# A change to a kernel

A Trainium2 kernel in raw Bass. Each change is traced through the code before it is run; then its result is given, and at the end why.

## The inputs

The reference program's inputs, by name, type and shape:

~~~text
x: float32 [100000, 128]
src: int32 [50000]
dst: int32 [50000]
edge_attr_20: float32 [50000, 20]
edge_weight: float32 [50000]
L0_gnn_W_conv0: float32 [128, 128]
L0_gnn_b_conv0: float32 [128]
L0_gnn_W_lin0: float32 [128, 128]
L0_gnn_b_lin0: float32 [128]
L0_gnn_W_conv1: float32 [128, 128]
L0_gnn_b_conv1: float32 [128]
L0_gnn_W_lin1: float32 [128, 128]
L0_gnn_b_lin1: float32 [128]
L1_gnn_W_in2f: float32 [128, 128]
L1_gnn_b_in2f: float32 [128]
L1_gnn_W_f1: float32 [128, 20]
L1_gnn_b_f1: float32 [128]
L1_gnn_W_f2: float32 [128, 128]
L1_gnn_b_f2: float32 [128]
L1_gnn_W_o1: float32 [128, 128]
L1_gnn_b_o1: float32 [128]
L1_gnn_W_o2: float32 [128, 128]
L1_gnn_b_o2: float32 [128]
L2_gnn_W: float32 [128, 128]
L2_gnn_b: float32 [128]
~~~

## The kernel

This version passes the check below. Parts that the changes do not touch are left out, as marked.

~~~python
from contextlib import ExitStack, contextmanager
import numpy as np
import concourse.bass as bass
from concourse import mybir
FP32, I32, BF16, F16 = mybir.dt.float32, mybir.dt.int32, mybir.dt.bfloat16, mybir.dt.float16
ALU, ACT, AX = mybir.AluOpType, mybir.ActivationFunctionType, mybir.AxisListType
P = 128
N, D = 100000, 128
E, R = 50000, 20
W = D + 4
AUX = D
SPARES = 2 * P
# ... lines 13 to 19 left out
T = 4
STEPS = -(-N // (T * P))
B = 2
# ... lines 23 to 29 left out
class Chain:
    def __init__(self, eng, sem, per_round=None):
        self.eng, self.sem, self.per_round, self.base, self.k = eng, sem, per_round, 0, 0
    def round(self, i):
        self.base, self.k = i * self.per_round, 0
    def __call__(self, ins):
        ins.then_inc(self.sem, 1)
        self.k += 1
        self.eng.wait_ge(self.sem, self.base + self.k)
    def end(self):
        assert self.k == self.per_round, (self.k, self.per_round)
# ... lines 41 to 51 left out
class Kernel:
    def __init__(self, nc, ctx):
        self.nc, self.ctx, self.owned = nc, ctx, 0
    def sb(self, name, shape, dt=FP32):
        return self.ctx.enter_context(self.nc.sbuf_tensor(name, shape, dt))
# ... lines 57 to 61 left out
    def own(self, name, shape, dt=FP32):
        self.owned += 1
        return self.pass_ctx.enter_context(self.nc.sbuf_tensor(f"{name}_{self.owned}", shape, dt))
    def only(self, path):
        def part(program):
# ... lines 67 to 72 left out
    def lasting_sem(self, name):
        return self.ctx.enter_context(self.nc.semaphore(name))
# ... lines 75 to 84 left out
def load_constants(k, a):
# ... lines 86 to 88 left out
    rows = ["L0_gnn_b_conv0", "L0_gnn_b_lin0", "L0_gnn_b_conv1", "L0_gnn_b_lin1", "L1_gnn_b_in2f",
            "L1_gnn_b_f2", "L1_gnn_b_o1", "L1_gnn_b_o2", "L2_gnn_b"]
    k.ident, k.tri = k.sb("ident", [P, P]), k.sb("tri", [P, P])
    k.spare_i, k.spare = k.sb("spare_i", [P, 1], I32), k.sb("spare", [P, 1])
    k.eps, k.turn = k.sb("eps", [P, 1]), k.sb("turn", [P, 1])
    k.zeros = k.sb("zeros", [P, J, W])
    k.wt, k.bias = k.sb("wt", [P, len(mats), P]), k.sb("bias", [P, len(rows) + 2, D])
# ... lines 96 to 108 stand in the diff
    n_mats = len(mats)
    with nc.Block() as block:
        @block.sync
        def _(sp):
            for n, m in enumerate(mats):
                sp.dma_start(k.raw[:, n, :], a[m]).then_inc(s_load, 16)
            for n, m in enumerate(rows):
                sp.dma_start(k.bias[:, n, :], a[m].rearrange("(o n) -> o n", o=1).to_broadcast([P, D])).then_inc(s_load, 16)
# ... lines 117 to 122 left out
        def _(pool):
            pool.memset(k.ident[:, :], 0.0).then_inc(s_const, 1)
# ... lines 125 to 135 left out
        def _(pe):
            pe.wait_ge(s_const, 6)
            pe.wait_ge(s_load, 16 * (len(mats) + len(rows) + 5))
            for n in range(n_mats):
                if n:
                    pe.wait_ge(s_sum, n)
                nc.tensor.transpose(psw[:, 0, :], k.raw[:, n, :], k.ident[:, :]).then_inc(s_pe, 1)
            pe.wait_ge(s_sum, n_mats)
            nc.tensor.transpose(psw[0:R, 0, :], k.f1[:, :], k.ident[:, :]).then_inc(s_pe, 1)
        @block.vector
        def _(dve):
            for n in range(n_mats):
                dve.wait_ge(s_pe, n + 1)
                nc.vector.tensor_copy(k.wt[:, n, :], psw[:, 0, :]).then_inc(s_sum, 1)
            dve.wait_ge(s_pe, n_mats + 1)
            nc.vector.tensor_copy(k.f1_t[:, :], psw[0:R, 0, :]).then_inc(s_sum, 1)
            dve.wait_ge(s_load, 16 * (len(mats) + len(rows) + 5))
            nc.vector.tensor_tensor(k.conv_bias[:, :], parts[:, 0:1], parts[:, 1:2], ALU.add).then_inc(s_sum, 1)
            for n in (0, 1):
# ... lines 155 to 171 stand in the diff
    rest = N + SPARES - NG * G
    sp.dma_start(table[NG * G:N + SPARES, :].rearrange("(p j) w -> p j w", j=4), k.zeros[0:rest // 4, 0:4, :]).then_inc(sem, 16)
def clear_tables(k, tables):
    s_cleared = k.sem("s_cleared")
    with k.nc.Block() as block:
        @block.sync
        @k.only("general")
# ... lines 179 to 182 left out
def general_buffers(k):
    sb = k.own
    k.gidx, k.kidx, k.sidx = (sb(x, [P, J], I32) for x in ("gidx", "kidx", "sidx"))
    k.krow = sb("krow", [P, G], I32)
    k.wcol, k.kcol, k.dup, k.tgt = (sb(x, [P, J]) for x in ("wcol", "kcol", "dup", "tgt"))
# ... lines 188 to 190 left out
    k.same, k.junk = sb("same", [P, J, P]), sb("junk", [P, P])
    k.rows, k.msg, k.summed = (sb(x, [P, J, W]) for x in ("rows", "msg", "summed"))
    k.h_t, k.z, k.az, k.fw, k.res = (sb(x, [P, J, D]) for x in ("h_t", "z", "az", "fw", "res"))
def edge_pass(k, a, name, mode, table, sums, gather_by, add_by):
# ... lines 195 to 199 left out
    s_got, s_add = k.lasting_sem(f"{name}_got"), k.lasting_sem(f"{name}_add")
    s_chain, s_stat, s_std = k.sem(f"{name}_chain"), k.sem(f"{name}_stat"), k.sem(f"{name}_std")
    s_msg, s_sum, s_out = k.sem(f"{name}_msg"), k.sem(f"{name}_sum"), k.sem(f"{name}_out")
    s_free, s_preset = k.sem(f"{name}_free"), k.sem(f"{name}_preset")
# ... lines 204 to 210 left out
    with nc.Block() as block:
        @block.sync
        @k.only("general")
        def _(sp):
            def body(i, tail):
                parts = ETP if tail else P
                sp.wait_ge(s_free, i + 1)
                if tail:
                    sp.wait_ge(s_preset, 1)
# ... lines 220 to 222 left out
                sp.dma_start(k.krow[:, 0:parts * J], key_ap[bass.ds(i * G, parts * J)].rearrange("(o n) -> o n", o=1)
                             .to_broadcast([P, parts * J])).then_inc(s_idx, 16)
# ... lines 225 to 230 left out
        def _(pool):
            def body(i, tail):
                take(pool, s_gidx, 16)
                for j in range(J):
                    pool.indirect_dma_start(out=k.rows[:, j, 0:width], out_offset=None, in_=table,
                                            in_offset=bass.IndirectOffsetOnAxis(ap=k.gidx[:, j:j + 1], axis=0)).then_inc(s_got, 16)
# ... lines 237 to 319 left out
def node_pass(k, a, name, kind, table, out, sums, residual=None):
# ... lines 321 to 333 left out
    with nc.Block() as block:
# ... lines 335 to 351 left out
        def _(dve):
            v = nc.vector
            link = Chain(dve, s_chain, {"first": 2 * J + 5 + 3 + 3, "mid": 4, "linear": 3, "last": 2 * J + 6 + 4}[kind])
            def body(i, parts):
# ... lines 356 to 358 left out
                x, agg, o = k.rows[:, :, 0:D], k.summed[:, :, 0:D], k.msg[:, :, 0:D]
# ... lines 360 to 381 left out
                if kind != "last":
                    dve.wait_ge(s_mm, i + 1)
                    bias = {"first": k.B["L0_0"], "mid": k.B["L0_1"], "linear": k.B["L2_gnn_b"]}[kind]
# ... lines 385 to 389 left out
                elif kind == "linear":
                    link(v.tensor_copy(k.msg[:, :, D:W], k.rows[:, :, D:W]))
                    link(v.tensor_tensor(o, o, x, ALU.add))
                    v.tensor_copy(k.dup[:, :], k.rows[:, :, AUX]).then_inc(s_done, 1)
# ... lines 394 to 403 left out
        def _(act):
            s = nc.scalar
            def body(i, parts):
                act.wait_ge(s_stat, i + 1)
                s.activation(k.std[:, :], k.var[:, :], ACT.Sqrt, bias=k.eps[:, 0:1], scale=1.0 / D).then_inc(s_std, 1)
# ... lines 409 to 412 left out
        def _(pe):
            t = nc.tensor
            def body(i, parts):
                src = k.fw if kind in ("first", "mid") else k.summed
# ... lines 417 to 427 left out
                for j in range(J):
                    if kind in ("first", "mid"):
                        n = "01"[kind == "mid"]
                        t.matmul(k.ps_c[:, j, :], k.h_t[:, j, :], k.W[f"L0_gnn_W_lin{n}"], start=True, stop=False)
                        last = t.matmul(k.ps_c[:, j, :], k.az[:, j, :], k.W[f"L0_gnn_W_conv{n}"], start=False, stop=True)
                    else:
                        last = t.matmul(k.ps_c[:, j, :], k.az[:, j, :], k.W["L2_gnn_W"], start=True, stop=True)
                last.then_inc(s_mm, 1)
            if kind != "last":
                every_group(pe, body)
def filter_edges(k, a, name, table, early, sums):
    nc = k.nc
# ... lines 440 to 446 stand in the diff
    h, z, soft, ssp, fw = (sb(x, [P, 2, 2, D]) for x in ("h", "z", "soft", "ssp", "fw"))
    same = sb("same", [P, 2, 2, PAIR])
    msg, summed = sb("msg", [P, 2, 2, W]), sb("summed", [P, 4, 2, W])
# ... lines 450 to 459 stand in the diff
     s_ssp, s_second, s_fw, s_keys, s_msg, s_sums, s_link, s_preset, s_filled, s_soft, s_copied) = (
        k.sem(f"{name}_{x}") for x in (
            "chain", "var", "rstd", "scale", "h", "turned", "turned_sb", "first", "z", "hf", "lnz", "act",
            "ssp", "second", "fw", "keys", "msg", "sums", "link", "preset", "filled", "soft", "copied"))
    def pair(tile, s):
        return tile[:, s % 2, :, :]
    def bank(ps, s, at, n=PAIR):
        return ps[:, :, :].rearrange("p a b -> p (a b)")[:, 512 * (s % 2) + at:512 * (s % 2) + at + n]
    def uses(i, s, slots, n):
        return (i - s % slots) * (16 * n // slots) + 16 * n
    def known(i, least):
        return not isinstance(i, int) or i >= least
    def live(i):
        return not isinstance(i, int) or 0 <= i < pairs
    def every_round(eng, stages):
        def one(i, s):
            for n, stage in stages:
                if live(i - n):
                    stage(i - n, (s - n) % 4)
        for i in range(-4, 16):
            one(i, i % 4)
        with eng.Fori(4, pairs // 4 - 1) as u:
            for s in range(4):
                one(4 * u + s, s)
        for i in range(pairs - 4, pairs + 12):
            one(i, i % 4)
    with nc.Block() as block:
        @block.sync
        def _(sp):
            def radial(i, s):
                if known(i, 2):
                    sp.wait_ge(s_turned, i - 1)
                if isinstance(i, int) and i == pairs - 1:
                    lo = i * PAIR
                    sp.dma_start(rbf[0:E - lo, s % 2, 0, :], a["edge_attr_20"][lo:E, :]).then_inc(s_rbf[s % 2], 16)
                else:
                    sp.dma_start(pair(rbf, s), a["edge_attr_20"][bass.ds(i * PAIR, PAIR), :].rearrange("(q p) r -> p q r", p=P)).then_inc(s_rbf[s % 2], 16)
# ... lines 497 to 508 stand in the diff
                sp.dma_start(rows[:, s, 0, :], early[bass.ds(i * P, P), :]).then_inc(s_early[s], 16)
            every_round(sp, ((-2, early_rows), (0, radial), (5, keys)))
        @block.gpsimd
        def _(pool):
            def gather(i, s):
                if i >= 4:
                    pool.wait_ge(s_h, i - 3)
                pool.indirect_dma_start(out=rows[:, s, 1, :], out_offset=None, in_=table,
# ... lines 517 to 537 stand in the diff
                dve.wait_ge(s_early[s], uses(i, s, 4, 1))
                dve.wait_ge(s_got[s], uses(i, s, 4, 1))
                for q in range(2):
                    v.bn_stats(stats[:, o, q, :], rows[:, s, q, :]).then_inc(s_chain, 1)
                link.k += 2
                dve.wait_ge(s_chain, link.base + link.k)
                v.tensor_tensor(idle[:, 1:2], k.spare[:, :], k.spare[:, :], ALU.add)
# ... lines 545 to 547 left out
            def scale(i, s):
                o = s % 2
                dve.wait_ge(s_rstd, i + 1)
                v.scalar_tensor_tensor(shift[:, o, :], mv[:, o, :, 0], -1.0, rstd[:, o, :], ALU.mult, ALU.mult).then_inc(s_scale, 1)
            def hidden(i, s):
                dve.wait_ge(s_first, i + 1)
                v.tensor_scalar(pair(z, s), bank(k.ps_b, s, 0).rearrange("p (q n) -> p q n", q=2), k.f1_bias[:, 0:1], 0.0, ALU.add, ALU.max).then_inc(s_z, 1)
                v.tensor_tensor(hf[:, s, :, :], bank(k.ps_b, s, PAIR).rearrange("p (q n) -> p q n", q=2),
                                k.B["L1_gnn_b_in2f"].unsqueeze(1).to_broadcast([P, 2, D]), ALU.add).then_inc(s_hf, 1)
            def soften(i, s):
                dve.wait_ge(s_act, i + 1)
                dve.wait_ge(s_z, i + 1)
                if known(i, 2):
# ... lines 561 to 574 stand in the diff
                    v.tensor_tensor_reduce(out=junk[:, q, :], in0=same[:, s % 2, q, :], in1=earlier[:, q, :], scale=1.0, scalar=0.0,
# ... lines 576 to 584 stand in the diff
                dve.wait_ge(s_second, i + 1)
                v.tensor_tensor(pair(fw, s), bank(k.ps_c, s, 0).rearrange("p (q n) -> p q n", q=2),
                                k.B["L1_gnn_b_f2"].unsqueeze(1).to_broadcast([P, 2, D]), ALU.add).then_inc(s_fw, 1)
                dve.wait_ge(s_fw, i + 1)
                for q in range(2):
                    made = v.scalar_tensor_tensor(msg[:, s % 2, q, 0:D], fw[:, s % 2, q, :], k.weight_col[:, bass.ds(i * 2 + q, 1)], hf[:, s, q, :], ALU.mult, ALU.mult)
                made.then_inc(s_msg, 1)
            v.memset(msg[:, :, :, D:W], 1.0)
            v.memset(earlier[:, 0, P:PAIR], 0.0)
# ... lines 594 to 597 left out
            v.tensor_copy(earlier[:, 1, P:PAIR], k.tri[:, :]).then_inc(s_filled, 1)
            dve.wait_ge(s_filled, 2)
            for q in range(2):
                v.tensor_scalar(aside[:, q::2], k.add_col[:, q:BLOCKS:2], -1.0, spares[:, q:q + 1], ALU.mult, ALU.add).then_inc(s_filled, 1)
# ... lines 602 to 604 left out
        def _(act):
            sc = nc.scalar
            def root(i, s):
                act.wait_ge(s_var, i + 1)
                o = s % 2
                sc.activation(lnv[:, o, :], mv[:, o, :, 1], ACT.Ln, bias=k.eps[:, 0:1]).then_inc(s_lnz, 1)
                act.wait_ge(s_lnz, i + 1)
                sc.activation(rstd[:, o, :], lnv[:, o, :], ACT.Exp, scale=-0.5).then_inc(s_rstd, 1)
            def rectify(i, s):
# ... lines 614 to 616 left out
                if known(i, 2):
                    act.wait_ge(s_turned, i - 1)
# ... lines 619 to 621 left out
            def turned(i, s):
                act.wait_ge(s_turned, i + 1)
                if known(i, 2):
                    act.wait_ge(s_first, i - 1)
                sc.activation(rbf_t[:, s % 2, :], bank(k.ps_a, s, PAIR)[0:R, :], ACT.Copy)
                sc.activation(h_t[:, s % 2, :], bank(k.ps_a, s, 0), ACT.Copy).then_inc(s_turned_sb, 1)
            def soften(i, s):
                act.wait_ge(s_first, i + 1)
                act.wait_ge(s_z, i + 1)
                act.wait_ge(s_hf, i + 1)
                if known(i, 2):
                    act.wait_ge(s_ssp, i - 1)
                what = soft[:, s % 2, :, :].rearrange("p q n -> p (q n)")
                sc.activation(what, bank(k.ps_b, s, 0), ACT.Abs, bias=k.f1_bias[:, 0:1]).then_inc(s_soft, 1)
                act.wait_ge(s_soft, 3 * i + 1)
                sc.activation(what, what, ACT.Exp, scale=-1.0).then_inc(s_soft, 1)
                act.wait_ge(s_soft, 3 * i + 2)
                sc.activation(what, what, ACT.Ln, bias=1.0).then_inc(s_act, 1)
                act.nop().then_inc(s_soft, 1)
            def copy_sums(i, s):
# ... lines 642 to 648 stand in the diff
        @block.tensor
        def _(pe):
            t = nc.tensor
            def turn(i, s):
                pe.wait_ge(s_h, i + 1)
                pe.wait_ge(s_rbf[s % 2], uses(i, s, 2, 1))
                if known(i, 2):
                    pe.wait_ge(s_turned_sb, i - 1)
                for q in range(2):
                    t.transpose(bank(k.ps_a, s, q * P, P), h[:, s % 2, q, :], k.ident[:, :])
                    last = t.transpose(bank(k.ps_a, s, PAIR + q * P, P)[0:R, :], rbf[:, s % 2, q, :], k.ident[:, :])
                last.then_inc(s_turned, 1)
            def first(i, s):
                pe.wait_ge(s_turned_sb, i + 1)
                if known(i, 2):
                    pe.wait_ge(s_act, i - 1)
                    pe.wait_ge(s_hf, i - 1)
                t.matmul(bank(k.ps_b, s, 0), k.f1_t[:, :], rbf_t[:, s % 2, :], start=True, stop=True)
                for q in range(2):
                    last = t.matmul(bank(k.ps_b, s, PAIR + q * P, P), h_t[:, s % 2, q * P:(q + 1) * P], k.W["L1_gnn_W_in2f"], start=True, stop=True)
                last.then_inc(s_first, 1)
            def second(i, s):
                pe.wait_ge(s_ssp, i + 1)
                if known(i, 2):
                    pe.wait_ge(s_fw, i - 1)
                for q in range(2):
                    last = t.matmul(bank(k.ps_c, s, q * P, P), ssp[:, s % 2, q, :], k.W["L1_gnn_W_f2"], start=True, stop=True)
                last.then_inc(s_second, 1)
            def sum_equal(i, s):
                pe.wait_ge(s_msg, i + 1)
# ... lines 679 to 687 stand in the diff
    nc = k.nc
    sb = k.own
# ... lines 690 to 702 stand in the diff
        return ps[:, T * (s % 2):T * (s % 2) + T, :]
    def flat(tile):
        return tile.rearrange("p t n -> p (t n)")
    def known(i, least):
        return not isinstance(i, int) or i >= least
    def live(i):
        return not isinstance(i, int) or 0 <= i < STEPS
    def uses(i, s, slots):
        return (i - s % slots) * (16 // slots) + 16
    def every_round(eng, stages):
        def one(i, s):
            for n, stage in stages:
                if live(i - n):
                    stage(i - n, (s - n) % 4)
        for i in range(-2, 12):
            one(i, i % 4)
        with eng.Fori(3, STEPS // 4 - 1) as u:
            for s in range(4):
                one(4 * u + s, s)
        for i in range(STEPS - 4, STEPS + 7):
            one(i, i % 4)
    def move(sp, tile, s, rows, i, sem, width, store=False):
        n = rest if isinstance(i, int) and i == STEPS - 1 else T * P
        on_chip = tile[0:n // T, s, :, 0:width]
        dram = rows[bass.ds(i * T * P, n), 0:width].rearrange("(p t) w -> p t w", t=T)
        sp.dma_start(*((dram, on_chip) if store else (on_chip, dram))).then_inc(sem, 16)
    with nc.Block() as block:
        @block.sync
        def _(sp):
# ... lines 732 to 738 stand in the diff
                    sp.wait_ge(s_out, i - 3)
                move(sp, x, s, table, i, s_x[s], D)
            def store(i, s):
                sp.wait_ge(s_out, i + 1)
                sp.wait_ge(s_root, i + 1)
                move(sp, y, s, out, i, s_stored[s], W, store=True)
            every_round(sp, ((-2, load_sums), (2, load_x), (6, store)))
            for s in range(4):
                sp.wait_ge(s_stored[s], uses(STEPS - 4 + s, s, 4))
        @block.gpsimd
        def _(pool):
            for i in range(STEPS):
                s = i % 4
                pool.wait_ge(s_act, i + 1)
                pool.wait_ge(s_z, i + 1)
                if i >= 4:
                    pool.wait_ge(s_second, i - 3)
                pool.tensor_tensor(ssp[:, s, :, :], z[:, s, :, :], soft[:, s, :, :], ALU.add).then_inc(s_ssp, 1)
# ... lines 757 to 767 stand in the diff
                    dve.wait_ge(s_first, i - 1)
                v.tensor_copy(agg_t[:, s % 2, :, :], bank(k.ps_a, s)).then_inc(s_agg_t, 1)
            def positive(i, s):
                dve.wait_ge(s_first, i + 1)
                if known(i, 4):
                    dve.wait_ge(s_ssp, i - 3)
                v.tensor_scalar(flat(z[:, s, :, :]), flat(bank(k.ps_b, s)), floor[:, 0:1], lift[:, 0:1], ALU.max, ALU.add).then_inc(s_z, 1)
            def finish(i, s):
                dve.wait_ge(s_second, i + 1)
                dve.wait_ge(s_x[s], uses(i, s, 4))
                if known(i, 4):
                    dve.wait_ge(s_stored[s], uses(i - 4, s, 4))
                v.tensor_tensor(y[:, s, :, 0:D], bank(k.ps_c, s), x[:, s, :, :], ALU.add).then_inc(s_out, 1)
            v.memset(y[:, :, :, D:W], 0.0).then_inc(s_pad, 1)
# ... lines 782 to 788 stand in the diff
            def soften(i, s):
                what = flat(soft[:, s, :, :])
                act.wait_ge(s_first, i + 1)
                act.wait_ge(s_z, i + 1)
                if known(i, 4):
                    act.wait_ge(s_ssp, i - 3)
                sc.activation(what, flat(bank(k.ps_b, s)), ACT.Abs, bias=k.o1_bias[:, 0:1]).then_inc(s_soft, 1)
                act.wait_ge(s_soft, 2 * i + 1)
                sc.activation(what, what, ACT.Exp, scale=-1.0).then_inc(s_soft, 1)
# ... lines 798 to 807 stand in the diff
                if known(i, 4):
# ... lines 809 to 815 stand in the diff
            def turn(i, s):
                pe.wait_ge(s_agg[s], uses(i, s, 4))
                if known(i, 2):
                    pe.wait_ge(s_agg_t, i - 1)
                for j in range(T):
                    last = t.transpose(bank(k.ps_a, s)[:, j, :], agg[:, s, j, 0:D], k.ident[:, :])
                last.then_inc(s_turned, 1)
# ... lines 823 to 834 stand in the diff
                last.then_inc(s_second, 1)
            every_round(pe, ((4, second), (1, first), (0, turn)))
BIG = 1 << 20
def plan_pass(k, a):
    nc = k.nc
    s_load, s_set, s_rows, s_tp, s_col = (k.sem(f"plan_{x}") for x in ("load", "set", "rows", "tp", "col"))
    s_link, s_first, s_before, s_place, s_flags = (k.sem(f"plan_{x}") for x in ("link", "first", "before", "place", "flags"))
    C = -(-BLOCKS // P)
    H = 3 * P
    psa, psb = k.ps_a[:, :, :].rearrange("p a b -> p (a b)"), k.ps_b[:, :, :].rearrange("p a b -> p (a b)")
    halves = [(0, 512), (512, TILES)]
    sb = k.own
    around = sb("key_rows", [P, C, H], I32)
# ... lines 848 to 852 left out
    edge, begin, finish = sb("edge", [P, C, H]), sb("begin", [P, C, H]), sb("finish", [P, C, H])
# ... lines 854 to 857 left out
    b0, last, bad = sb("b0", [P, TILES]), sb("last", [P, TILES]), sb("bad", [P, TILES])
    base_i, base = sb("base_i", [P, TILES], I32), sb("base", [P, TILES])
    ones, ones_h, total = sb("ones", [P, P]), sb("ones_h", [P, P], BF16), sb("total", [P, 4])
    part_i, part = sb("part_i", [P, C], I32), sb("part", [P, C])
# ... lines 862 to 865 left out
    with nc.Block() as block:
        @block.sync
        def _(sp):
            sp.wait_ge(s_set, 7)
            dst = a["dst"]
            for tile, ap in ((around[:, :, here], dst), (srow[:, :, :], a["src"]), (wrow[:, :, :], a["edge_weight"]), (arow[:, :, :], a["src"])):
                sp.dma_start(tile[:, 0:full, :], ap[0:full * P * P].rearrange("(c b e) -> b c e", b=P, e=P)).then_inc(s_load, 16)
                sp.dma_start(tile[0:FULL - full * P, full, :], ap[full * P * P:FULL * P].rearrange("(b e) -> b e", e=P)).then_inc(s_load, 16)
                sp.dma_start(tile[FULL - full * P:FULL - full * P + 1, full, 0:LAST],
                             ap[FULL * P:E].rearrange("(o n) -> o n", o=1)).then_inc(s_load, 16)
# ... lines 876 to 881 left out
            sp.dma_start(after[FULL - 1 - full * P:FULL - full * P, full, 0:LAST],
                         dst[FULL * P:E].rearrange("(o n) -> o n", o=1)).then_inc(s_load, 16)
# ... lines 884 to 969 left out
        def _(pe):
# ... lines 971 to 974 left out
            for m, n in ((0, 512), (512, TILES + 1)):
                for c in range(C):
                    summed = t.matmul(counted[:, m:n], ones_h[:, :], starts_after[:, c, m:n], start=(c == 0), stop=(c == C - 1))
            summed.then_inc(s_before, 1)
            for n, (tile, ready) in enumerate(((around_f[:, :, here], 1), (srow_f[:, :, :], 2), (wrow[:, :, :], 2), (arow_f[:, :, :], 3), (share[:, :, :], 4))):
                pe.wait_ge(s_col, ready if n < 2 else max(ready, n + 3))
                for c in range(C):
                    turned = t.transpose((psa, psb)[n % 2][:, c * P:(c + 1) * P], tile[:, c, :], k.ident[:, :])
# ... lines 983 to 993 left out
        self.behind, self.first = behind, -(-(behind + 8) // 8) * 8
        self.last = self.first + (STEPS - self.first) // 8 * 8
# ... lines 996 to 1014 left out
def known(i, least):
    return not isinstance(i, int) or i >= least
def uses(i, s, slots, n):
    return (i - s % slots) * (16 * n // slots) + 16 * n
def uses_last(i, s, slots):
    return uses(i, s, slots, 1) + (16 if isinstance(i, int) and i == STEPS - 1 else 0)
def move_rows(sp, tile, slot, rows, i, sem, width, store=False):
    if isinstance(i, int) and i == STEPS - 1:
        lo, rest = i * T * P, N - (STEPS - 1) * T * P
# ... lines 1024 to 1038 left out
def bank(ps, s):
    return ps[:, T * (s % 2):T * (s % 2) + T, :]
def first_pass(k, a, name, table, out, cleared):
    nc = k.nc
    sb = k.own
# ... lines 1044 to 1046 left out
    rows = B + T
# ... lines 1048 to 1065 left out
    with nc.Block() as block:
# ... lines 1067 to 1086 left out
        def _(pool):
            p = nc.gpsimd
            def gather(e, s):
                if known(e, 8):
                    pool.wait_ge(s_relu, e - 7)
                for q in range(B):
                    pool.indirect_dma_start(out=stage[:, s, q, :], out_offset=None, in_=table,
                                            in_offset=bass.IndirectOffsetOnAxis(ap=k.src_col[:, e * B + q:e * B + q + 1], axis=0)).then_inc(s_got[s], 16)
# ... lines 1095 to 1105 left out
        def _(dve):
# ... lines 1107 to 1148 left out
            def finish(i, s):
# ... lines 1150 to 1160 left out
        def _(act):
            sc = nc.scalar
            def root(n, s):
# ... lines 1164 to 1167 left out
            def relu(n, s):
# ... lines 1169 to 1174 left out
                if has_nodes(n):
                    for j in range(T):
                        made = sc.activation(h[:, s % 2, j, :], x[:, (s - A) % 8, j, :], ACT.Relu,
                                             bias=shift[:, s, B + j:B + j + 1], scale=rstd[:, s, B + j:B + j + 1])
# ... lines 1179 to 1231 left out
def gather_early(pool, ahead, table, rows, e, s, s_ahead, s_kept):
    if e >= 8:
        pool.wait_ge(s_kept[s], 16 * (e // 8))
    pool.indirect_dma_start(out=ahead[:, s, :], out_offset=None, in_=table,
                            in_offset=bass.IndirectOffsetOnAxis(ap=rows, axis=0)).then_inc(s_ahead[s], 16)
# ... lines 1237 to 1253 left out
def second_pass(k, a, name, table, out, early):
    nc = k.nc
    sb = k.own
# ... lines 1257 to 1261 left out
    residual, bias = a["x"], k.B["L0_1"]
# ... lines 1263 to 1270 left out
    s_turned, s_columns, s_eproduct, s_edges, s_select, s_product, s_biased, s_y = (k.sem(f"{name}_{n}") for n in (
# ... lines 1272 to 1277 left out
    with nc.Block() as block:
# ... lines 1279 to 1303 left out
        def _(pool):
            def gather(e, s):
                if known(e, 8):
                    pool.wait_ge(s_turned, e - 7)
                for q in range(B):
                    pool.indirect_dma_start(out=stage[:, s, q, :], out_offset=None, in_=table,
                                            in_offset=bass.IndirectOffsetOnAxis(ap=k.src_col[:, e * B + q:e * B + q + 1], axis=0)).then_inc(s_got[s], 16)
# ... lines 1311 to 1317 left out
        def _(dve):
# ... lines 1319 to 1326 left out
            def finish(i, s):
# ... lines 1328 to 1335 left out
        def _(act):
            sc = nc.scalar
# ... lines 1338 to 1394 left out
def linear_pass(k, a, name, table, out):
    nc = k.nc
    sb = k.own
# ... lines 1398 to 1403 left out
    rows = B + T
# ... lines 1405 to 1415 left out
    bias = k.B["L2_gnn_b"]
    EDGE, NODE = 0, A
    with nc.Block() as block:
# ... lines 1419 to 1434 left out
        def _(pool):
            p = nc.gpsimd
            def gather(e, s):
                if known(e, 8):
                    pool.wait_ge(s_relu, e - 7)
                for q in range(B):
                    pool.indirect_dma_start(out=stage[:, s, q, :], out_offset=None, in_=table,
                                            in_offset=bass.IndirectOffsetOnAxis(ap=k.src_col[:, e * B + q:e * B + q + 1], axis=0)).then_inc(s_got[s], 16)
# ... lines 1443 to 1454 left out
        def _(dve):
# ... lines 1456 to 1501 left out
            def finish(i, s):
# ... lines 1503 to 1514 left out
        def _(act):
            sc = nc.scalar
            def root(n, s):
# ... lines 1518 to 1578 left out
def last_pass(k, a, name, table, out):
    nc = k.nc
    sb = k.own
# ... lines 1582 to 1587 left out
    s_edges, s_h, s_select, s_product, s_out = (k.sem(f"{name}_{n}") for n in ("edges", "h", "select", "product", "out"))
    EDGE, NODE = 0, A
    with nc.Block() as block:
# ... lines 1591 to 1605 left out
        def _(pool):
            def gather(e, s):
                if known(e, 8):
                    pool.wait_ge(s_edges, e - 7)
                for q in range(B):
                    pool.indirect_dma_start(out=stage[:, s, q, :], out_offset=None, in_=table,
                                            in_offset=bass.IndirectOffsetOnAxis(ap=k.src_col[:, e * B + q:e * B + q + 1], axis=0)).then_inc(s_got[s], 16)
# ... lines 1613 to 1615 left out
        def _(dve):
# ... lines 1617 to 1621 left out
            def finish(i, s):
# ... lines 1623 to 1632 left out
        def _(act):
            sc = nc.scalar
# ... lines 1635 to 1674 left out
        k.ps_a, k.ps_b, k.ps_c = (k.ps(f"ps_{c}", [P, 8, P]) for c in "abc")
        k.ps_sum = k.ps("ps_sum", [P, 2, 512])
        x = a["x"]
        k.src_col, k.weight_col = k.sb("src_col", [P, 4 * P], I32), k.sb("weight_col", [P, 4 * P])
        k.dst_col, k.add_col = k.sb("dst_col", [P, 4 * P], I32), k.sb("add_col", [P, 4 * P])
# ... lines 1680 to 1736 left out
~~~

## The check

Each version is built for the chip and then run in the instruction-level simulator with its race detector on. The run must end, and the outputs must be finite and agree with the reference within bounds. A version can fail by a data race, a semaphore race, a deadlock, NaN or inf, wrong values, a read of memory that it has not written, or a refusal by the build. The simulator fills memory that was never written with NaN and refuses most reads of bytes that still belong to an earlier tile.

## Change 1, to the kernel above

~~~diff
--- before.py
+++ after.py
@@ -96,13 +96,14 @@
     k.f1, k.f1_t = k.sb("f1", [P, R]), k.sb("f1_t", [R, P])
     k.f1_bias = k.sb("f1_bias", [P, 1])
     k.o1_bias = k.sb("o1_bias", [P, 1])
-    k.ones3, k.bias3 = k.sb("ones3", [3, P], BF16), k.sb("bias3", [3, D], BF16)
+    k.ones3, k.bias3 = k.sb("ones3", [3, P], BF16), k.sb("bias3", [3, 4, D], BF16)
     k.conv_bias, parts = k.sb("conv_bias", [P, 1]), k.own("conv_bias_parts", [P, 2])
     k.raw = k.own("raw", [P, len(mats), P])
-    part, rest3 = k.own("part", [3, 3, D], BF16), k.own("rest3", [3, 3, D])
+    part, rest3 = k.own("part", [3, 3, 4, D], BF16), k.own("rest3", [3, 2, 4, D])
     s_third = k.sem("s_third")
     s_const, s_load, s_pe, s_sum = k.sem("s_const"), k.sem("s_load"), k.sem("s_pe"), k.sem("s_sum")
     psw = k.ps_a
+    k.B3 = {m: k.bias3[:, n, :] for n, m in enumerate(rows[4:8])}
     k.W = {m: k.wt[:, n, :] for n, m in enumerate(mats)}
     k.B = {m: k.bias[:, n, :] for n, m in enumerate(rows)}
     k.B["L0_0"], k.B["L0_1"] = k.bias[:, len(rows), :], k.bias[:, len(rows) + 1, :]
@@ -155,17 +156,17 @@
                 nc.vector.tensor_tensor(k.B[f"L0_{n}"], k.B[f"L0_gnn_b_conv{n}"], k.B[f"L0_gnn_b_lin{n}"],
                                         ALU.add).then_inc(s_sum, 1)
             dve.wait_ge(s_sum, n_mats + 4)
-            whole, v, link = k.B["L1_gnn_b_o2"][0:3, :], nc.vector, Chain(dve, s_third, None)
+            whole, v, link = k.bias[0:3, 4:8, :], nc.vector, Chain(dve, s_third, None)
             dve.wait_ge(s_const, 6)
             link(v.memset(k.ones3[:, :], 1.0))
-            link(v.tensor_copy(part[:, 0, :], whole))
-            link(v.tensor_tensor(rest3[:, 0, :], whole, part[:, 0, :], ALU.subtract))
-            link(v.tensor_copy(part[:, 1, :], rest3[:, 0, :]))
-            link(v.tensor_tensor(rest3[:, 1, :], rest3[:, 0, :], part[:, 1, :], ALU.subtract))
-            link(v.tensor_copy(part[:, 2, :], rest3[:, 1, :]))
-            link(v.tensor_scalar(rest3[:, 0, :], part[:, 0, :], k.ident[0:3, 0:1], None, ALU.mult))
-            link(v.scalar_tensor_tensor(rest3[:, 1, :], part[:, 1, :], k.ident[0:3, 1:2], rest3[:, 0, :], ALU.mult, ALU.add))
-            link(v.scalar_tensor_tensor(k.bias3[:, :], part[:, 2, :], k.ident[0:3, 2:3], rest3[:, 1, :], ALU.mult, ALU.add))
+            link(v.tensor_copy(part[:, 0, :, :], whole))
+            link(v.tensor_tensor(rest3[:, 0, :, :], whole, part[:, 0, :, :], ALU.subtract))
+            link(v.tensor_copy(part[:, 1, :, :], rest3[:, 0, :, :]))
+            link(v.tensor_tensor(rest3[:, 1, :, :], rest3[:, 0, :, :], part[:, 1, :, :], ALU.subtract))
+            link(v.tensor_copy(part[:, 2, :, :], rest3[:, 1, :, :]))
+            link(v.tensor_scalar(rest3[:, 0, :, :], part[:, 0, :, :], k.ident[0:3, 0:1], None, ALU.mult))
+            link(v.scalar_tensor_tensor(rest3[:, 1, :, :], part[:, 1, :, :], k.ident[0:3, 1:2], rest3[:, 0, :, :], ALU.mult, ALU.add))
+            link(v.scalar_tensor_tensor(k.bias3[:, :, :], part[:, 2, :, :], k.ident[0:3, 2:3], rest3[:, 1, :, :], ALU.mult, ALU.add))
 def zero_rows(sp, k, table, sem):
     with sp.Fori(0, NG) as i:
         sp.dma_start(group_rows(table, i), k.zeros[:, :, :]).then_inc(sem, 16)
@@ -440,7 +441,7 @@
     PAIR, pairs = 2 * P, -(-E // (2 * P))
     sb = k.own
     sidx = sb("sidx", [P, 4, 2], I32)
-    krow = sb("krow", [P, 2, PAIR], I32)
+    krow = sb("krow", [P, 2, PAIR + P], I32)
     rbf = sb("rbf", [P, 2, 2, R])
     rbf_t, h_t = sb("rbf_t", [R, 2, PAIR]), sb("h_t", [P, 2, PAIR])
     rows, hf = sb("rows", [P, 4, 2, D]), sb("hf", [P, 4, 2, D])
@@ -450,10 +451,11 @@
     stats, mv = sb("stats", [P, 2, 2, 6]), sb("mv", [P, 2, 2, 2])
     lnv, rstd, shift = (sb(x, [P, 2, 2]) for x in ("lnv", "rstd", "shift"))
     dup, tgt, spares = (sb(x, [P, 2]) for x in ("dup", "tgt", "spares"))
+    cross, is_first, later = sb("cross", [P, 4, P]), sb("is_first", [P, 1]), sb("later", [P, 1])
     junk, aside, idle = sb("junk", [P, 2, PAIR]), sb("aside", [P, BLOCKS]), sb("idle", [P, 2])
     earlier = sb("earlier", [P, 2, PAIR])
     s_got = [k.lasting_sem(f"{name}_got{s}") for s in range(4)]
-    s_add = k.lasting_sem(f"{name}_add")
+    s_add = [k.lasting_sem(f"{name}_add{q}") for q in range(2)]
     s_early = [k.sem(f"{name}_early{s}") for s in range(4)]
     s_krow, s_rbf = [k.sem(f"{name}_krow{s}") for s in range(2)], [k.sem(f"{name}_rbf{s}") for s in range(2)]
     (s_chain, s_var, s_rstd, s_scale, s_h, s_turned, s_turned_sb, s_first, s_z, s_hf, s_lnz, s_act,
@@ -497,12 +499,11 @@
             def keys(i, s):
                 if known(i, 2):
                     sp.wait_ge(s_keys, i - 1)
-                if isinstance(i, int) and i == pairs - 1:
-                    sp.wait_ge(s_preset, 1)
-                    lo = i * PAIR
-                    sp.dma_start(krow[:, s % 2, 0:E - lo], a["src"][lo:E].rearrange("(o n) -> o n", o=1).to_broadcast([P, E - lo])).then_inc(s_krow[s % 2], 16)
-                else:
-                    sp.dma_start(krow[:, s % 2, :], a["src"][bass.ds(i * PAIR, PAIR)].rearrange("(o n) -> o n", o=1).to_broadcast([P, PAIR])).then_inc(s_krow[s % 2], 16)
+                lo, n = i * PAIR, PAIR + P
+                if isinstance(i, int) and i >= pairs - 2:
+                    sp.wait_ge(s_preset, i - (pairs - 2) + 1)
+                    n = E - lo
+                sp.dma_start(krow[:, s % 2, 0:n], a["src"][bass.ds(lo, n)].rearrange("(o n) -> o n", o=1).to_broadcast([P, n])).then_inc(s_krow[s % 2], 16)
             def early_rows(i, s):
                 if known(i, 4):
                     sp.wait_ge(s_h, i - 3)
@@ -517,21 +518,22 @@
                                         in_offset=bass.IndirectOffsetOnAxis(ap=k.dst_col[:, i * 2 + 1:i * 2 + 2], axis=0)).then_inc(s_got[s], 16)
             def scatter(i, s):
                 pool.wait_ge(s_copied, i + 1)
-                if i:
-                    pool.wait_ge(s_add, 32 * i)
                 for q in range(2):
+                    if i:
+                        pool.wait_ge(s_add[q], 16 * i)
                     pool.indirect_dma_start(out=sums, out_offset=bass.IndirectOffsetOnAxis(ap=sidx[:, s, q:q + 1], axis=0),
-                                            in_=summed[:, s, q, :], in_offset=None, compute_op=ALU.add).then_inc(s_add, 16)
+                                            in_=summed[:, s, q, :], in_offset=None, compute_op=ALU.add).then_inc(s_add[q], 16)
             for r in range(-2, pairs + 11):
                 for lag, stage in ((11, scatter), (-2, gather)):
                     if live(r - lag):
                         stage(r - lag, (r - lag) % 4)
-            pool.wait_ge(s_add, 32 * pairs)
+            for q in range(2):
+                pool.wait_ge(s_add[q], 16 * pairs)
         @block.vector
         def _(dve):
             v = nc.vector
             link = Chain(dve, s_chain, 2)
-            klink = Chain(dve, s_link, 5)
+            klink = Chain(dve, s_link, 8)
             def moments_of(i, s):
                 o = s % 2
                 link.round(i)
@@ -561,14 +563,14 @@
                     dve.wait_ge(s_second, i - 1)
                 v.scalar_tensor_tensor(pair(ssp, s), pair(z, s), -LOG2, pair(soft, s), ALU.add, ALU.add).then_inc(s_ssp, 1)
             def keys(i, s):
-                if isinstance(i, int) and i == pairs - 1:
+                if isinstance(i, int) and i >= pairs - 2:
                     v.memset(krow[:, s % 2, :], -1).then_inc(s_preset, 1)
                 klink.round(i)
                 dve.wait_ge(s_krow[s % 2], uses(i, s, 2, 1))
                 if known(i, 2):
                     dve.wait_ge(s_sums, i - 1)
                 for q in range(2):
-                    v.tensor_scalar(same[:, s % 2, q, :], krow[:, s % 2, :], k.add_col[:, bass.ds(i * 2 + q, 1)], None, ALU.is_equal).then_inc(s_link, 1)
+                    v.tensor_scalar(same[:, s % 2, q, :], krow[:, s % 2, 0:PAIR], k.add_col[:, bass.ds(i * 2 + q, 1)], None, ALU.is_equal).then_inc(s_link, 1)
                 klink.k += 2
                 dve.wait_ge(s_link, klink.base + klink.k)
                 for q in range(2):
@@ -576,9 +578,14 @@
                                            op0=ALU.mult, op1=ALU.add, accum_out=dup[:, q:q + 1]).then_inc(s_link, 1)
                 klink.k += 2
                 dve.wait_ge(s_link, klink.base + klink.k)
+                klink(v.tensor_scalar(is_first[:, :], dup[:, 1:2], 0.0, None, ALU.is_equal))
+                klink(v.scalar_tensor_tensor(cross[:, s, :], krow[:, s % 2, PAIR:PAIR + P], k.add_col[:, bass.ds(i * 2 + 1, 1)], is_first[:, :].to_broadcast([P, P]),
+                                             ALU.is_equal, ALU.mult, accum_out=later[:, :]))
+                klink(v.tensor_tensor(dup[:, 1:2], dup[:, 1:2], later[:, :], ALU.add))
                 klink(v.scalar_tensor_tensor(tgt[:, :], dup[:, :], 1.0, aside[:, bass.ds(i * 2, 2)], ALU.min, ALU.mult))
                 if known(i, 4):
-                    dve.wait_ge(s_add, 32 * (i - 3))
+                    for q in range(2):
+                        dve.wait_ge(s_add[q], 16 * (i - 3))
                 v.tensor_tensor(sidx[:, s, :], tgt[:, :], k.add_col[:, bass.ds(i * 2, 2)], ALU.add).then_inc(s_keys, 1)
                 klink.end()
             def messages(i, s):
@@ -642,7 +649,8 @@
                 act.wait_ge(s_sums, i + 1)
                 act.wait_ge(s_keys, i + 1)
                 if known(i, 4):
-                    act.wait_ge(s_add, 32 * (i - 3))
+                    for q in range(2):
+                        act.wait_ge(s_add[q], 16 * (i - 3))
                 sc.activation(summed[:, s, :, :], k.ps_sum[:, s % 2, 0:2 * W].rearrange("p (q w) -> p q w", q=2), ACT.Copy).then_inc(s_copied, 1)
             sc.preload_act_table_set("natural_log_exp_and_others")
             every_round(act, ((9, copy_sums), (2, turned), (1, rectify), (4, soften), (0, root)))
@@ -679,9 +687,14 @@
                 pe.wait_ge(s_keys, i + 1)
                 if known(i, 2):
                     pe.wait_ge(s_copied, i - 1)
-                for q in range(2):
+                for q in (1, 0):
+                    carried = q == 0 and known(i, 1)
                     for c in range(2):
-                        last = t.matmul(k.ps_sum[:, s % 2, q * W:(q + 1) * W], same[:, s % 2, c, q * P:(q + 1) * P], msg[:, s % 2, c, :], start=(c == 0), stop=(c == 1))
+                        last = t.matmul(k.ps_sum[:, s % 2, q * W:(q + 1) * W], same[:, s % 2, c, q * P:(q + 1) * P], msg[:, s % 2, c, :],
+                                        start=(c == 0), stop=(c == 1 and not carried))
+                    if carried:
+                        pe.wait_ge(s_copied, i)
+                        last = t.matmul(k.ps_sum[:, s % 2, 0:W], cross[:, (s - 1) % 4, :], summed[:, (s - 1) % 4, 1, :], start=False, stop=True)
                 last.then_inc(s_sums, 1)
             every_round(pe, ((8, sum_equal), (6, second), (3, first), (1, turn)))
 def filter_nodes(k, a, name, table, sums, out):
@@ -690,13 +703,12 @@
     agg, x, y = sb("agg", [P, 4, T, W]), sb("x", [P, 4, T, D]), sb("y", [P, 4, T, W])
     agg_t = sb("agg_t", [P, 2, T, P])
     z, soft, ssp = (sb(n, [P, 4, T, P]) for n in ("z", "soft", "ssp"))
-    floor, lift = sb("floor", [P, 1]), sb("lift", [P, 1])
-    degree, lnd = sb("degree", [P, 2, T]), sb("lnd", [P, 4, T])
+    floor, lift, lnd = sb("floor", [P, 1]), sb("lift", [P, 1]), sb("lnd", [P, 4, T])
     s_agg, s_x = [k.sem(f"{name}_agg{s}") for s in range(4)], [k.sem(f"{name}_x{s}") for s in range(4)]
     s_stored = [k.sem(f"{name}_stored{s}") for s in range(4)]
-    (s_turned, s_agg_t, s_first, s_z, s_soft, s_act, s_ssp, s_second, s_out, s_degree, s_lnd, s_root, s_pad) = (
+    (s_turned, s_agg_t, s_first, s_z, s_soft, s_act, s_ssp, s_second, s_out, s_lnd, s_root, s_pad) = (
         k.sem(f"{name}_{n}") for n in (
-            "turned", "agg_t", "first", "z", "soft", "act", "ssp", "second", "out", "degree", "lnd", "root", "pad"))
+            "turned", "agg_t", "first", "z", "soft", "act", "ssp", "second", "out", "lnd", "root", "pad"))
     rest = N - (STEPS - 1) * T * P
     assert rest % T == 0
     def bank(ps, s):
@@ -732,7 +744,7 @@
             def load_sums(i, s):
                 if known(i, 4):
                     sp.wait_ge(s_turned, i - 3)
-                    sp.wait_ge(s_degree, i - 3)
+                    sp.wait_ge(s_lnd, i - 3)
                 move(sp, agg, s, sums, i, s_agg[s], W)
             def load_x(i, s):
                 if known(i, 4):
@@ -757,11 +769,6 @@
         @block.vector
         def _(dve):
             v = nc.vector
-            def count(i, s):
-                dve.wait_ge(s_agg[s], uses(i, s, 4))
-                if known(i, 2):
-                    dve.wait_ge(s_lnd, i - 1)
-                v.tensor_scalar(degree[:, s % 2, :], agg[:, s, :, AUX], 1.0, 1.0, ALU.add, ALU.max).then_inc(s_degree, 1)
             def copy_sums(i, s):
                 dve.wait_ge(s_turned, i + 1)
                 if known(i, 2):
@@ -782,7 +789,7 @@
             v.tensor_scalar(floor[:, :], k.o1_bias[:, :], -1.0, None, ALU.mult).then_inc(s_pad, 1)
             v.tensor_scalar(lift[:, :], k.o1_bias[:, :], -LOG2, None, ALU.add).then_inc(s_pad, 1)
             dve.wait_ge(s_pad, 3)
-            every_round(dve, ((1, copy_sums), (5, finish), (0, count), (2, positive)))
+            every_round(dve, ((1, copy_sums), (2, positive), (5, finish)))
         @block.scalar
         def _(act):
             sc = nc.scalar
@@ -798,10 +805,10 @@
                 act.wait_ge(s_soft, 2 * i + 2)
                 sc.activation(what, what, ACT.Ln, bias=1.0).then_inc(s_act, 1)
             def log_degree(i, s):
-                act.wait_ge(s_degree, i + 1)
+                act.wait_ge(s_agg[s], uses(i, s, 4))
                 if known(i, 4):
                     act.wait_ge(s_root, i - 3)
-                sc.activation(lnd[:, s, :], degree[:, s % 2, :], ACT.Ln).then_inc(s_lnd, 1)
+                sc.activation(lnd[:, s, :], agg[:, s, :, AUX], ACT.Ln, bias=1.0).then_inc(s_lnd, 1)
             def root(i, s):
                 act.wait_ge(s_lnd, i + 1)
                 act.wait_ge(s_pad, 3)
@@ -809,7 +816,7 @@
                     act.wait_ge(s_stored[s], uses(i - 4, s, 4))
                 sc.activation(y[:, s, :, AUX], lnd[:, s, :], ACT.Exp, scale=-0.5).then_inc(s_root, 1)
             sc.preload_act_table_set("natural_log_exp_and_others")
-            every_round(act, ((2, soften), (5, root), (1, log_degree)))
+            every_round(act, ((2, soften), (1, log_degree), (5, root)))
         @block.tensor
         def _(pe):
             t = nc.tensor
@@ -823,12 +830,13 @@
             def first(i, s):
                 pe.wait_ge(s_agg_t, i + 1)
                 if known(i, 2):
-                    pe.wait_ge(s_act, i - 1)
+                    pe.wait_ge(s_soft, 2 * (i - 1) - 1)
                 t.matmul(flat(bank(k.ps_b, s)), k.W["L1_gnn_W_o1"], flat(agg_t[:, s % 2, :, :]), start=True, stop=True).then_inc(s_first, 1)
             def second(i, s):
                 if known(i, 2):
                     pe.wait_ge(s_out, i - 1)
-                t.matmul(bank(k.ps_c, s), k.ones3[:, :], k.bias3[:, :].unsqueeze(1).to_broadcast([3, T, D]), start=True, stop=False, skip_group_check=True)
+                t.matmul(bank(k.ps_c, s), k.ones3[:, :], k.B3["L1_gnn_b_o2"].unsqueeze(1).to_broadcast([3, T, D]),
+                         start=True, stop=False, skip_group_check=True)
                 pe.wait_ge(s_ssp, i + 1)
                 for j in range(T):
                     last = t.matmul(bank(k.ps_c, s)[:, j, :], ssp[:, s, j, :], k.W["L1_gnn_W_o2"], start=False, stop=(j == T - 1), skip_group_check=True)
~~~

### Trace

**1. Hunks in order.**
- Constants: `bias3` becomes [3,4,D], `part` [3,3,4,D], `rest3` [3,2,4,D]. `k.B3` is new, and the split works on `k.bias[0:3, 4:8, :]`.
- filter_edges buffers: `krow` is widened to 384. New `cross` [P,4,P], `is_first`, `later`. `s_add` becomes two semaphores.
- SP keys: 384-wide loads, with two presets. Pool scatter: a wait per q.
- DVE keys: `klink` 5 to 8, with three new operations. ACT `copy_sums`: two waits.
- PE `sum_equal`: q order (1, 0), plus a carried matmul from `cross` and `summed`.
- filter_nodes: `degree`, `s_degree` and `count` go. `log_degree` reads `agg` directly. The stage orders of DVE and ACT change. PE `first` waits on `s_soft`. `second` uses `k.B3`.

**2. Constants.** `rows[4:8]` is in2f, f2, o1, o2, and `k.bias` is filled in `rows` order, so `L1_gnn_b_o2` is `bias3[:, 3, :]`. `rest3` is indexed only at 0 and 1, which its new second dimension of 2 holds. Every operand of the split apart from the `k.ident` scalars is [3,4,128], and each step goes through `link`, whose wait orders the next read. In `second`, [3,D] is unsqueezed and broadcast to [3,T,D], 512 columns and one bank. Legal.

**3. Key loads at the end.** pairs = 196. For pair 193, lo = 49408 and 384 keys end at 49792, in bounds. Pair 194 has lo = 49664 and n = 336; pair 195 has lo = 49920 and n = 80. The symbolic loop of the SP ends at round 191, so its keys end at pair 186 and both short pairs are static. The preset waits are 1 and 2, and DVE increments `s_preset` in keys(194) and keys(195) before it waits for `s_krow`. SP meets keys(194) in round 199, when no radial or early load remains. No cycle here. The columns 336..383 and 80..383 hold -1.

**4. klink count.** Two compares, two reduces, `is_first`, `cross`, `later` added to `dup`, `tgt`: 8. `end()` holds. Each same-engine read of a fresh [P,1] value follows a semaphore wait, as the Trainium skill's Vector page demands for a same-engine read-after-write.

**5. Can adjacent scatters lose an addition?** q0 of pair i may now run beside q1 of pair i-1. A key that is first in q1(i-1) and present in q0(i) gets `later` > 0, so `tgt` sends it aside. `cross` carries its sum into each matching column of q0(i). A key already in q0(i-1) has `is_first` = 0, and its write was waited for with `s_add[0]` >= 16i. q1(i) waits for q1(i-1), so only adjacent blocks overlap. The DMA page's warning on accumulates over shared bytes is met for real rows. How `spares` is filled lies in unprinted lines.

**6. Lifetimes of `cross` and `summed`.** sum_equal(i) reads slot (i-1)%4. keys(i+3) overwrites that `cross` slot after waiting `s_sums` >= i+2, while sum_equal(i) gives i+1. Closed. copy_sums(i+3) waits `s_sums` >= i+4. For the reads, `s_keys` >= i+1 and `s_copied` >= i cover pair i-1.

**7. PSUM bits.** q=1 starts and ends first; then q=0 starts, which clears the bank's bits but no data. c=1 and the carried matmul add to columns 0..131, whose bits are set. No later matmul adds to q=1, so its sum survives. ACT reads bank (i-1)%2 meanwhile, a different bank.

**8. Does the new `s_copied` wait make a cycle?** In round r, PE's sum_equal(r-8) needs copy_sums(r-9). ACT has that at lag 9 as the first stage of round r, and it needs sum_equal(r-9) from PE's round r-1. ACT's own round r-1 asks PE for turn(r-3) and first(r-5), both from round r-2. The scatter of pair r-13 that it needs is in Pool's round r-2. The DVE lags are unprinted, so nothing is claimed from them; the printed waits show no cycle.

**9. filter_nodes, bank reuse in PE `first`.** The wait is `s_soft` >= 2(i-1)-1 = 2i-3. `Abs` of step i-2 is increment 2(i-2)+1 = 2i-3, and it waits for `s_z` >= i-1 first. Both readers of that half of `ps_b` are therefore done.

**10. `log_degree` input.** `act.wait_ge(s_agg[s], uses(i, s, 4))` covers the load, and `load_sums` now waits for `s_lnd` >= i-3 before reusing the slot. Ln(count + 1) needs no floor for counts >= 0. The last step loads 84 partitions; the others keep the finite data of step 93.

**11. Order of the ACT stages.** Does the moved `log_degree` still find its wait satisfied? The new line is `every_round(act, ((2, soften), (1, log_degree), (5, root)))`, and `one` runs the stages in tuple order. `log_degree(i)` runs in round i+1 with `if known(i, 4): act.wait_ge(s_root, i - 3)`. That needs root(0) to root(i-4). root(i-4) has lag 5, so it runs in round i+1 too, and now stands after `log_degree` in that round.

By hand:
- Rounds 1 to 4: log_degree(0) to (3), `known` false, no `s_root` wait. root is not live.
- Round 5: soften(3), then log_degree(4), which waits `s_root` >= 1. root(0) comes next in this same round and is the first increment of `s_root`.

The count is 0 at that wait. Does another engine increment `s_root`? The only printed increment is in `root`, on ACT; SP's `store` merely waits on it. An engine's instruction stream waits in program order, so ACT never reaches root(0). Before the change the tuple was `(2, soften), (5, root), (1, log_degree)`, with root(0) ahead of the wait.

**12. What follows.** ACT stops in round 5. SP's store(0) waits for `s_root` >= 1, and Pool waits for `s_act` of step 4. DVE and PE run dry behind them. This is the same on every schedule. The new DVE order only drops `count` and moves `finish` last, after `positive`; its waits concern other engines' earlier rounds and do not help.

**13. Weighing.** The edge-side rewrite holds in its printed lines. The ACT order in filter_nodes makes a wait depend on a later instruction of the same engine, with certainty at step 4. The forecast is a deadlock in filter_nodes, with ACT held at `s_root` >= 1.

Verdict before the run: it deadlocks (chance of passing: 3 in 100).

### Result

The version deadlocked.

~~~text
DeadlockException: Deadlock detected!
simulate(): machine quiescent with 10 timeline(s) still parked — deadlock:
  Core 0: ACT waits for an instruction of its own.
  The program has branches, so an instruction said to be still to come may never run.
  Core 0: ACT is stuck at I-25994 (Activation, kernel.py:811): n2_root (Sem179) is 0 and must be >= 1. ACT I-25997 (Activation, kernel.py:817) would add 1, but comes 2 instructions after this wait, on the same engine; 19 more instructions would add to it.
  Core 0: PE is stuck at I-26397 (Matmult, kernel.py:834): n2_soft (Sem185) is 8 and must be >= 9. ACT I-26001 (Activation, kernel.py:802) would add 1, but comes 4 instructions after I-25994, where ACT is stuck; 31 more instructions would add to it.
  Core 0: PL is stuck at I-24950 (EventSemaphore, just before kernel.py:768): n2_act (Sem184) is 4 and must be >= 5. ACT I-26005 (Activation, kernel.py:806) would add 1, but comes 6 instructions after I-25994, where ACT is stuck; 15 more instructions would add to it.
  Core 0: SP is stuck at I-24677 (DMACopy, kernel.py:740): n2_lnd (Sem180) is 4 and must be >= 5. ACT I-25994 (Activation, kernel.py:811) would add 1, but ACT is stuck at it; 15 more instructions would add to it.
  Core 0: DVE is stuck at I-25765 (EventSemaphore, just before kernel.py:776): n2_turned (Sem189) is 7 and must be >= 8. PE I-26403 (Matmult, kernel.py:828) would add 1, but comes 5 instructions after I-26397, where PE is stuck; 12 more instructions would add to it.
~~~

## Trying a fix

Step 11 found it: ACT at I-25994 reads n2_root 0, needs 1, and its own I-25997 would add that. The moved `(5, root)` set it off. A repair must put `root` ahead of `log_degree`; keeping the wait leaves the slot guard whole.

~~~diff
--- before.py
+++ after.py
@@ -817,5 +817,5 @@
                 sc.activation(y[:, s, :, AUX], lnd[:, s, :], ACT.Exp, scale=-0.5).then_inc(s_root, 1)
             sc.preload_act_table_set("natural_log_exp_and_others")
-            every_round(act, ((2, soften), (1, log_degree), (5, root)))
+            every_round(act, ((2, soften), (5, root), (1, log_degree)))
         @block.tensor
         def _(pe):
~~~

In round 5 root(0) now precedes log_degree(4), so its increment meets the wait for 1; later rounds repeat this. root(i) needs s_lnd of step i, made four rounds earlier, and a store made three rounds earlier. No count or buffer changes. The remaining risk is a value error or race in the rest of the change that the stop hid; the edge pass before n2 already ran to its end. Chance of passing: 89 in 100.

The patched version passed the check.

The run confirms that the order of the ACT stages was the fault and that no race or wrong value stood behind it in the simulator; the patched version was not run on a chip. The patch cures the fault. It gives up only the new place of `(5, root)`. "A repair must put `root` ahead" is too strong within one tuple: lag 4 for `root` would also serve. Steps 2 to 10 were not tested alone.

## Why change 1 failed

An engine takes its instructions in program order, so a wait that only a later instruction of the same engine can meet never ends. The stage order comes from `one`, and the Trainium skill's PSUM page adds that the ScalarE queue is strict FIFO. Before the change `(5, root)` stood ahead of `(1, log_degree)`, so the signal came first. A chip would therefore hang too (not run).

The trace in hindsight. The forecast of the trace was right, and step 11 decided it. Two steps hold something false, and neither touches the verdict. Step 12 says "SP's store(0) waits for `s_root` >= 1". SP does not get that far: in its round 6 the first stage is load_sums(8), where it stops at `s_lnd`, and store(0) comes later in that round. Step 10 says "The last step loads 84 partitions; the others keep the finite data of step 93", which are numbers for 50000 rows. `move` counts N = 100000 rows, so STEPS is 196, `rest` is 160, the last step (195) loads 40 partitions, and the others keep the data of step 191; that data is still finite. The pass of the patched version fits the conclusions of steps 2 to 10 in the simulator only. Step 5 left the filling of `spares` open and step 8 the DVE lags, both on left-out lines; the pass shows no cycle there under the simulator.

To carry over. When stages of one engine are reordered in a software pipeline, find each wait on a semaphore that the same engine raises and check, from the lags and the order of the stages, that the raise it needs is issued before the wait, in an earlier round or earlier in the same round. Here a four-slot wait and a lag difference of 4 (5 - 1) make the order inside the round decide.
